# A change to a kernel

A Trainium2 kernel in raw Bass. Each change is traced through the code before it is run; then its result is given, and at the end why.

## The inputs

From the reference program:

~~~python
kernel_name = 'mk_conv_attn_hybrid_d2_conv_nhwc256_r4_683bda'
~~~

The reference program's inputs, by name, type and shape:

~~~text
x: float32 [16, 16, 16, 64]
L0_conv_Wi: float32 [64, 64]
L0_conv_bi: float32 [64]
L0_conv_Wl: float32 [64, 64]
L0_conv_bl: float32 [64]
L0_conv_Wg: float32 [64, 64]
L0_conv_bg: float32 [64]
L0_conv_Wo: float32 [64, 64]
L0_conv_bo: float32 [64]
L0_conv_gamma: float32 [64]
L0_conv_beta: float32 [64]
L1_attn_w_qkv: float32 [64, 192]
L1_attn_b_qkv: float32 [192]
L1_attn_w_proj: float32 [64, 64]
L1_attn_b_proj: float32 [64]
L1_ffn_W_gat: float32 [64, 16]
L1_ffn_att_src: float32 [4, 4]
L1_ffn_att_dst: float32 [4, 4]
L1_ffn_b_gat: float32 [16]
L1_ffn_ln_gamma: float32 [16]
L1_ffn_ln_beta: float32 [16]
L1_ffn_W1: float32 [4, 64, 128]
L1_ffn_b1: float32 [4, 128]
L1_ffn_W2: float32 [4, 128, 64]
L1_ffn_b2: float32 [4, 64]
L1_ffn_edge_index: int32 [2, 262144]
~~~

## The kernel

This version passes the check below. Parts that the changes do not touch are left out, as marked.

~~~python
from contextlib import ExitStack
import numpy as np
import concourse.bass as bass
from concourse import mybir
F32 = mybir.dt.float32
BF16 = mybir.dt.bfloat16
I32 = mybir.dt.int32
U16 = mybir.dt.uint16
ALU = mybir.AluOpType
ACT = mybir.ActivationFunctionType
AX = mybir.AxisListType
P = 128
B, HH, WW, C = 16, 16, 16, 64
U = 2
NP_ = HH * WW // U
T = B * HH * WW
COLS = T // U
CH = 512
NCH = COLS // CH
HEADS, D = 16, 4
# ... lines 21 to 25 left out
E_N = 262144
EXP = 4
FF = 128
GF = 16
PER = T // P
BUCKET = PER * T
EC = E_N // P
SEG, SEG_R = 128, 3
CAP = 184
SEG2_R = 5
L1N, L3N = EC // SEG * SEG_R * 8, 8 * SEG2_R * 8
USUAL = 160
# ... lines 38 to 43 stand in the diff
MCOLS = 4 + GF + 4 + 1
def shape_constants():
    def bf16_bits(x):
        return (np.ascontiguousarray(x, np.float32).view(np.uint32) >> 16).astype(np.uint16)
    r = np.arange(P)
    ident = np.eye(P, dtype=np.float32)
    pair = ((r[:, None] % C) // 2 == (r[None, :] % C) // 2).astype(np.float32) / (2 * HH * WW)
    mean = (r[:, None] // C == r[None, :] // C).astype(np.float32) / C
    ones3 = ((r % 32 >= 24) & (r % 32 < 27)).astype(np.float32)[:, None]
    f = np.float32
    upper = np.tile((r + 1) * f(BUCKET), (P, 1)).astype(f)
    lower = np.tile(r * f(BUCKET), (P, 1)).astype(f)
    cols = np.stack([r * BUCKET, r * PER, r % PER], 1).astype(f)
    cf = np.concatenate([ident, pair, mean, ones3, upper, lower, cols, np.tile(np.arange(PER), (P, 1)).astype(f)], 1)
    blocks = []
    for terms in (TERMS, TERMS_K):
        for g2 in range(2):
            m = np.zeros((P, P), np.float32)
            for j in range(4):
                for blk, term in enumerate(terms):
                    for d in range(D):
                        m[32 * term + 16 * g2 + D * j + d, 32 * j + blk * D + d] = 1
# ... lines 66 to 72 stand in the diff
    with ctx:
        def sb(name, shape, dt=F32):
            return ctx.enter_context(nc.sbuf_tensor(name, shape, dt))
        def sem(name):
            return ctx.enter_context(nc.semaphore(name))
        psum = ctx.enter_context(nc.psum_tensor("psum", [P, 8, CH], F32))
        ps = psum[:]
        lo = psum[:, 0:4, :].rearrange("p b c -> p (b c)")
        hi = psum[:, 4:8, :].rearrange("p b c -> p (b c)")
        cF = sb("cF", [P, 5 * P + 4 + PER])
        upper, lower = cF[:, 3 * P + 1:4 * P + 1], cF[:, 4 * P + 1:5 * P + 1]
        my_lower, my_first, my_j = (cF[:, 5 * P + 1 + n:5 * P + 2 + n] for n in range(3))
        jrow = cF[:, 5 * P + 4:5 * P + 4 + PER]
# ... lines 86 to 90 left out
        def part2(off, n, dt=F32):
            t = arena2[:, off:off + n]
            return t if dt == F32 else t.bitcast(dt)
# ... lines 94 to 98 left out
        wqkv = sb("wqkv", [P, 3 * C])
# ... lines 100 to 103 left out
        bv = sb("bv", [P, C])
        xtok = arena3[:, 0, :].rearrange("p (b c) -> p b c", b=B)
        xa = arena3[:, 1, :]
        work = sb("work", [P, 10, COLS])
        bufs = [work[:, n, :] for n in range(10)]
# ... lines 109 to 133 left out
        w2 = sb("w2", [P, EXP, C])
        b1c = sb("b1c", [P, EXP])
        b2b = sb("b2b", [P, EXP, C])
        ed = part2(0, 2048, I32)
        es = part2(2048, 2048, I32)
        key0, hl, ktmp = part2(4096, EC), part2(6144, EC, BF16).rearrange("p (s c) -> p s c", s=2), part2(8192, EC)
        high, low = part2(12800, EC, I32), arena3[:, 2, :].bitcast(I32)
        esf_ = part2(2048, EC)
# ... lines 142 to 144 left out
        cand = work[:, 7, 0:1024].rearrange("p (s q) -> p s q", s=8)
        kept2 = work[:, 7, 1024:1024 + L3N]
        upto = work[:, 8, 0:8 * CAP].rearrange("p (n b l) -> p n b l", n=4, b=2)
        excess = work[:, 8, 8 * CAP:8 * CAP + P]
        kept2_last = kept2.rearrange("p (n e) -> p n e", e=40)[:, :, 39]
        hl2 = part2(14880, EC, BF16).rearrange("p (s c) -> p s c", s=2)
        tail = work[:, 9, COLS - 1536:COLS]
        keys = work[:, 6, 0:CAP]
        dl = work[:, 6, CAP:2 * CAP]
        idx = sb("idx", [P, CAP], I32)
        idt = work[:, 5, 0:CAP].bitcast(I32)
        endf = wqkv[:, 0:CAP]
        endt = cF[0:LT, 3 * P + 1:5 * P + 1].rearrange("p (t b) -> p t b", t=2)
        over = sb("over", [P, 9])
        onehot = work[0:LT, 3:7, :].rearrange("p n (b j) -> p (n b) j", j=PER)
        onehott_all = work[:, 1:3, :].rearrange("p n c -> p (n c)")
        onehott = onehott_all[:, 0:PER * CAP // 2].bitcast(BF16).rearrange("p (b l) -> p b l", l=CAP)
        exs = work[0:LT, 0, :]
        dlb = work[:, 6, 2 * CAP:2 * CAP + CAP // 2].bitcast(BF16)
        gath = work[:, 7:10, :].rearrange("p n c -> p (n c)")[:, 0:CAP * NF].rearrange("p (l f) -> p l f", f=NF)
        ft = part2(0, 6144)[0:LT, :].rearrange("p (t f b) -> p t f b", t=2, f=NF)
        wm = part2(6144, 6400)[0:LT, :].rearrange("p (t b f) -> p t b f", t=2, f=MCOLS)
# ... lines 167 to 171 left out
        elog = part2(12544, 1024)[0:LT, :].rearrange("p (t h b) -> p t h b", t=2, h=4)
        emax = part2(13568, 1024)[0:LT, :].rearrange("p (t h b) -> p t h b", t=2, h=4)
# ... lines 174 to 177 left out
        ncl, pen4, srow = part2(17056, PER), part2(17088, PER), part2(17120, NF)
        st_den = sb("st_den", [P, PER, 4])
        hbt = ft_hbt = part2(13312, 768).rearrange("p (b u f) -> p b u f", b=B, u=U)
        oh = part2(0, (HB + LB) * HC, BF16).rearrange("p (n j c) -> p n j c", n=2, j=HB + LB)
# ... lines 182 to 187 stand in the diff
        fold = part2(12288, LB)
        dcr = part2(9728, 256).rearrange("p (b f) -> p b f", f=8)
        yb = arena3[:].rearrange("p n c -> p (n c)").rearrange("p (t e c) -> p t e c", t=B * U, e=EXP)
        fin = work[:, 0, :].rearrange("p (t c) -> p t c", c=C)
        gates = part2(1792, 128).rearrange("p (b e) -> p b e", e=EXP)
        gtok = part2(1920, 128).rearrange("p (b f) -> p b f", f=U * EXP)
# ... lines 194 to 196 left out
        hld = nc.dram_tensor("digits", [P, 2 * EC], BF16).ap()
        featd = nc.dram_tensor("node_columns", [NF, T], F32).ap()
        sumd = nc.dram_tensor("general_sums", [T, 4 + GF], F32).ap()
        GC = 8
        iota = part2(0, T)
        edi, esi = part2(T, EC, I32), part2(T + EC, EC, I32)
        edf, esf = part2(T + 2 * EC, EC), part2(T + 3 * EC, EC)
# ... lines 204 to 206 left out
        ohs = work[:, 0:8, :].rearrange("p n c -> p (n c)").bitcast(BF16).rearrange("p (c s) -> p c s", c=GC)
        pairs, absent, score, feat, prod = (work[:, 2 * n:2 * n + 2, :].rearrange("p n c -> p (n c)") for n in range(5))
        columns = work[0:NF, 0:2, :].rearrange("p n c -> p (n c)")
# ... lines 210 to 233 left out
        (ed_loaded, tab_stored, td_loaded, jp_loaded, dl_stored, dlb_loaded, fw_loaded) = (sem(n) for n in (
             "edges_loaded", "rows_stored", "td_loaded", "jp_loaded", "dl_stored", "dlb_loaded", "ffn_loaded"))
        weighed = sem("experts_weighed_by_vector")
        gates_turned, gtok_ready, scaled = (sem(n) for n in ("gates_in_token_rows", "token_gates_copied", "experts_scaled_by_scalar"))
        fold_ready, folded = sem("fold_ready"), sem("counts_folded")
        (slots_ready, slots_turned, over_ready, over_max, idx_ready, dl_turned, dl_used, hb_ready, hb_done, h_ready, h_used,
         cnt_done, f1_ready, hid_done, f2_ready, y_done) = (sem(n) for n in (
# ... lines 241 to 246 stand in the diff
             "merge_exp", "gates_done", "x2t_ready", "final_done", "onehot_done"))
        final_chain = sem("final_chain")
        own_sorted, upto_ready, upto_used = (sem(n) for n in ("own_sorted", "upto_ready", "upto_used"))
        ft_first = sem("first_half_copied")
# ... lines 251 to 257 stand in the diff
        tns_ready, exs_done = sem("chunk_staged"), sem("node_scores_copied")
        gathered = (sem("first_half_gathered"), sem("second_half_gathered"))
        pool_went_on = sem("pool_went_on")
        gch = sem("graph_chain")
        wext_done = sem("wext_done")
        class Steps:
            def __init__(self, eng, sem):
                self.eng, self.sem, self.n, self.base = eng, sem, 0, 0
            def step(self, ins):
                self.n += 1
                ins.then_inc(self.sem, 1)
            def wait(self):
                self.eng.wait_ge(self.sem, self.base + self.n)
            def link(self, ins):
                self.step(ins)
                self.wait()
# ... lines 274 to 291 left out
        def later(i, first):
            return not isinstance(i, int) or i > first
        def cs(c):
            return slice(c * CH, (c + 1) * CH)
        gt = gtok.rearrange("p b (u e) -> p (b u) e", e=EXP)
        block = ctx.enter_context(nc.Block())
        def by_node(rows, q):
            return rows[1024 * q:1024 * q + 1024, :].rearrange("(p j) f -> j p f", j=PER)
        @block.sync
        def _(sp):
# ... lines 302 to 306 left out
            for n, w in enumerate(("L0_conv_Wi", "L0_conv_Wg", "L0_conv_Wl", "L0_conv_Wo", "L1_attn_w_proj")):
                for u in range(U):
                    sp.dma_start(wbd[C * u:C * u + C, n, C * u:C * u + C], a[w]).then_inc(s_w, 16)
            for u in range(U):
                sp.dma_start(wqkv[C * u:C * u + C, :], a["L1_attn_w_qkv"]).then_inc(s_w, 16)
            sp.dma_start(cB.bitcast(U16), cb).then_inc(s_cb, 16)
            sp.wait_ge(hl_ready, 1)
            sp.dma_start(hld, hl.rearrange("p s c -> p (s c)")).then_inc(hl_stored, 16)
            sp.wait_ge(s_wo, NCH)
            for u in range(U):
                sp.dma_start(wext[C * u:C * u + C, 0:GF], a["L1_ffn_W_gat"]).then_inc(fw_loaded, 16)
                sp.dma_start(w1[C * u:C * u + C, :, :], a["L1_ffn_W1"].rearrange("e c f -> c e f")).then_inc(fw_loaded, 16)
            sp.dma_start(w2[:], a["L1_ffn_W2"].rearrange("e f c -> f e c")).then_inc(fw_loaded, 16)
            for e in range(EXP):
                sp.dma_start(b1c[:, e:e + 1], a["L1_ffn_b1"][e].rearrange("(f k) -> f k", k=1)).then_inc(fw_loaded, 16)
            for c in range(NCH):
                sp.wait_ge(s_tt, c + 1)
                cols = slice(2 * c * CH, 2 * (c + 1) * CH)
                for t in range(3):
                    for s_ in range(4):
                        sp.dma_start(stack[32 * t:32 * t + 32, s_, cols], flat_terms[32 * s_:32 * s_ + 32, t, cols]).then_inc(stacked[min(c, 1)], 16)
            sp.wait_ge(o_done, B)
            sp.dma_start(hl2.rearrange("p s c -> p (s c)"), hld).then_inc(hl_loaded, 16)
            sp.dma_start(part2(8192, 2048, U16), jpat).then_inc(jp_loaded, 16)
# ... lines 331 to 335 left out
            sp.dma_start(srow[:], tab[T - 1:T, :].broadcast_to([P, NF])).then_inc(td_loaded, 16)
            sp.wait_ge(idx_ready, 1)
            sp.dma_start(dld, dlb).then_inc(dl_stored, 16)
            sp.wait_ge(ln_out, 2 * NCH)
            sp.wait_ge(dl_stored, 16)
            for q in range(4):
                sp.dma_start(onehott[32 * q:32 * q + 32, :, :].rearrange("p b l -> p (b l)"),
                             dld[32 * q:32 * q + 32, :].rearrange("(a p) l -> a (p l)", a=1).broadcast_to([PER, PER * CAP])).then_inc(dlb_loaded, 16)
# ... lines 344 to 349 left out
        def _(pool):
            def largest():
                pool.wait_ge(over_ready, 1)
                pool.partition_all_reduce(over[:, 7:9], over[:, 5:7], P, bass.bass_isa.ReduceOp.max).then_inc(over_max, 1)
            gp = Steps(pool, pool_steps)
            def edge_keys():
                pool.wait_ge(ed_loaded, 32)
                gp.step(pool.tensor_scalar(ktmp, es, float(T - 1), float(4 * T * T), ALU.is_ge, ALU.mult))
                gp.link(pool.tensor_scalar(key0, ed, float(T), 1.0, ALU.mult, ALU.add))
                gp.step(pool.tensor_copy(esf_, es))
                gp.link(pool.tensor_tensor(key0, key0, ktmp, ALU.add))
                gp.link(pool.tensor_tensor(key0, key0, esf_, ALU.add))
                gp.link(pool.tensor_scalar(ktmp, key0, float(T * T), 1.0, ALU.is_lt, ALU.mult))
                pool.tensor_tensor(key0, key0, ktmp, ALU.mult).then_inc(keys_ready, 1)
                pool.wait_ge(keys_ready, 1)
# ... lines 365 to 372 stand in the diff
            pool.dma_start(bqk[:, :], a["L1_attn_b_qkv"][0:2 * C].rearrange("(c k) -> c k", k=1)).then_inc(s_rows, 16)
            pool.dma_start(bv[:, :], a["L1_attn_b_qkv"][2 * C:3 * C].rearrange("(k c) -> k c", k=1).broadcast_to([P, C])).then_inc(s_rows, 16)
            for n, w in enumerate(("L1_ffn_att_src", "L1_ffn_att_dst")):
                pool.dma_start(attb[:, n, :], a[w].rearrange("(a h) e -> a (h e)", a=1).broadcast_to([P, GF])).then_inc(s_rows, 16)
            for n, w in enumerate(("L1_ffn_b_gat", "L1_ffn_ln_gamma", "L1_ffn_ln_beta")):
                pool.dma_start(b16[:, n, :], a[w].rearrange("(a h) -> a h", a=1).broadcast_to([P, GF])).then_inc(s_rows, 16)
            pool.dma_start(b2b[:].rearrange("p e c -> p (e c)"), a["L1_ffn_b2"].rearrange("(a e) c -> a (e c)", a=1).broadcast_to([P, EXP * C])).then_inc(s_rows, 16)
# ... lines 380 to 387 left out
            def body(i, buf, one, two, three):
# ... lines 389 to 392 left out
                pool.tensor_copy(vstage[:, buf, :, :, 0:VW], v1[:, bass.ds(i * U, U), :, :]).then_inc(staged, 1)
            def keys_upto(pair):
# ... lines 395 to 398 left out
                for n in range(2):
                    gp.step(pool.tensor_scalar(upto[:, pair % 4, n, :], own, upper[:, 2 * pair + n:2 * pair + n + 1], None, ALU.is_le))
                gp.wait()
                pool.tensor_tensor(upto[:, pair % 4, :, :], upto[:, pair % 4, :, :],
                                   own.rearrange("p (n l) -> p n l", n=1).broadcast_to([P, 2, CAP]), ALU.mult).then_inc(upto_ready, 1)
# ... lines 404 to 412 left out
                pool.wait_ge(stacked[n], STACKED[n])
            pool.memset(rest, 0.0).then_inc(rest_zeroed, 1)
            pool.wait_ge(rest_zeroed, 1)
# ... lines 416 to 421 stand in the diff
            pool.wait_ge(idx_ready, 1)
            pool.wait_ge(tab_stored, 16)
            gather(0, LT, gathered[0])
            gather(LT, USUAL, gathered[1])
            with pool.If(longer > 0):
                gather(USUAL, CAP, rest_gathered)
# ... lines 428 to 438 stand in the diff
                pool.dma_start(esi, a["L1_ffn_edge_index"][0].rearrange("(p c) -> p c", p=P)).then_inc(ge_loaded, 16)
                pool.wait_ge(gcol_copied, 2)
                pool.dma_start(featd, columns).then_inc(gcol_stored, 16)
                pool.wait_ge(gcol_stored, 16)
                with pool.Fori(0, T // P, 1) as t:
                    pool_wait((gcounted, t + 1))
                    pool.dma_start(grow, tab[bass.ds(t * P, P), :]).then_inc(grow_loaded, 16)
                    for h in range(4):
                        pool_wait((ghead_done, t * 4 + h + 1))
                        pool.dma_start(score, featd[GF + h:GF + h + 1, :].broadcast_to([P, T])).then_inc(gscore_loaded, 16)
                        for e in range(4):
                            pool_wait((gfeat_done, t * GF + 4 * h + e + 1))
                            pool.dma_start(feat, featd[4 * h + e:4 * h + e + 1, :].broadcast_to([P, T])).then_inc(gfeat_loaded, 16)
                    pool_wait((gsum_ready, t + 1))
                    pool.dma_start(sumd[bass.ds(t * P, P), :], gsum).then_inc(gsum_stored, 16)
# ... lines 454 to 458 left out
        def _(pe):
# ... lines 460 to 469 left out
            for w in range(3):
                if w == 2:
                    pe.wait_ge(s_act, NCH)
                for c in range(NCH):
                    pe.matmul(ps[:, 4 * (w % 2) + c, :], wbd[:, w, :], xn[:, c * CH:(c + 1) * CH],
# ... lines 475 to 607 left out
            for c in range(NCH):
                pe.wait_ge(ln_out, NCH + c + 1)
                for b in range(4 * c, 4 * c + 4):
                    for u in range(U):
                        mm = pe.matmul(ps[:, u, b * NF:(b + 1) * NF], tn[C * u:C * u + C, b * P:(b + 1) * P],
                                       wext[C * u:C * u + C, :], start=True, stop=True)
            mm.then_inc(hb_ready, 1)
            pe.wait_ge(idx_ready, 1)
            for n, src in enumerate((dl, endf)):
                for t in range(2):
                    mm = pe.transpose(ps[0:LT, 6, (2 * n + t) * P:(2 * n + t + 1) * P], src[:, t * LT:(t + 1) * LT], ident)
            mm.then_inc(dl_turned, 1)
            pe.wait_ge(fw_loaded, 16 * 9)
            def up(i, e):
                n = 8 * i + 2 * e
                if e == 0:
# ... lines 624 to 629 stand in the diff
                    pe.matmul(ps[:, 4 * (e % 2) + u, :], w1[C * u:C * u + C, e, :], tns[C * u:C * u + C, :],
                              start=True, stop=True).then_inc(f1_ready, 1)
            def down(i, m):
                e, u, n = m // 2, m % 2, 8 * i + m
# ... lines 634 to 642 stand in the diff
                for c in range(HC):
                    r = slice(LB * (c % 4), LB * (c % 4) + LB)
                    mm = pe.matmul(ps[r, 7, 0:HB], oh[:, buf, HB:HB + LB, c], oh[:, buf, 0:HB, c],
                                   start=first and c < 4, stop=last and c >= HC - 4)
                mm.then_inc(h_used, 1)
            def chunk(i, first, last):
                up(i, 0)
                for m in range(8):
# ... lines 651 to 653 left out
                    count(i * 16 + 2 * m, 0, first and m == 0, False)
# ... lines 655 to 662 left out
            def turn(t):
                pe.wait_ge(gathered[t], 16 * (LT, USUAL - LT)[t])
                if t:
                    pe.wait_ge(lists_gathered, 1)
                for f in range(NF - 4):
                    mm = pe.transpose(ps[0:LT, f // 4, (f % 4) * P:(f % 4 + 1) * P], gath[:, t * LT:(t + 1) * LT, f], ident)
                mm.then_inc(ft_ready, 1)
            pe.wait_ge(y_done, 8 * NCH)
# ... lines 671 to 674 left out
            for t in range(2):
                for p in range(32):
                    for part in range(3):
                        mm = pe.matmul(ps[:, (t * 32 + p) // 16, p % 16 * 32:(p % 16 + 1) * 32],
                                       ot_all[:, p * CAP + t * LT:p * CAP + t * LT + P],
# ... lines 680 to 684 left out
            for t in range(2):
                for h in range(4):
                    mm = pe.transpose(ps[0:LT, 5 + t, h * P:(h + 1) * P], mseg[:, h, t * LT:(t + 1) * LT], ident)
# ... lines 688 to 731 left out
        def _(act):
            for n, w in enumerate(("L0_conv_bi", "L0_conv_bg", "L0_conv_bl", "L0_conv_gamma", "L0_conv_beta", "L0_conv_bo", "L1_attn_b_proj")):
                for u in range(U):
                    act.dma_start(bcol[C * u:C * u + C, n:n + 1], a[w].rearrange("(c k) -> c k", k=1)).then_inc(s_b, 16)
# ... lines 736 to 741 left out
            for c in range(NCH):
                act.wait_ge(s_z, c + 1)
                act.activation(inp[:, c * CH:(c + 1) * CH], ps[:, c, :], ACT.Silu, bias=bcol[:, BI:BI + 1]).then_inc(s_act, 1)
            for c in range(NCH):
                act.wait_ge(s_z, NCH + c + 1)
                act.activation(gate[:, c * CH:(c + 1) * CH], ps[:, 4 + c, :], ACT.Silu, bias=bcol[:, BG:BG + 1]).then_inc(s_act, 1)
            la_v = la[:].rearrange("p (n a) -> p a n", a=B)
            lb_v = lb[:].rearrange("p (a c h) -> p a h c", a=B, c=8)
            for c in range(NCH):
                act.wait_ge(s_z, 2 * NCH + c + 1)
                src = ps[:, c, :]
                act.activation(sq[:, c * CH:(c + 1) * CH], src, ACT.Sigmoid, scale=-1.0, bias=bcol[:, NBL:NBL + 1]).then_inc(s_act, 1)
# ... lines 754 to 772 left out
            act.wait_ge(s_rows, 16 * 8)
            for c in range(NCH):
                for u in range(U):
                    act.wait_ge(s_qk, 2 * c + u + 1)
                    act.activation(qkf[:, u, c * CH:(c + 1) * CH], ps[:, 4 * u + c, :], ACT.Identity, bias=bqk[:, 0:1]).then_inc(s_qkf, 1)
            def take(i, buf, s):
                act.wait_ge(ex_ready, i * 4 + s + 1)
                dst = qke[:, buf, s // 2, 2 * (s % 2):2 * (s % 2) + 2, :].rearrange("p g q -> p (g q)")
                if s < 2:
                    act.copy(dst, ps[:, 7, :]).then_inc(qke_ready, 1)
                else:
                    act.activation(dst, ps[:, 7, :], ACT.Identity, bias=ones3).then_inc(qke_ready, 1)
            def body(i, buf, one, two, three):
                for m in range(8):
                    if two:
# ... lines 788 to 791 left out
                        if m == 4:
# ... lines 793 to 795 left out
                            act.copy(ots[:, 0:2, :].rearrange("p g q -> p (g q)"), ps[:, 6, :]).then_inc(oe_done, 1)
                    if three and m % 2:
                        take(i + 1, (buf + 1) % 3, m // 2)
                if two:
                    act.wait_ge(pv_done, (i - 1) * 8 + 8)
                    act.copy(ots[:, 2:4, :].rearrange("p g q -> p (g q)"), ps[:, 6, :]).then_inc(oe_done, 1)
# ... lines 802 to 804 left out
            for c in (1, 3):
                act.wait_ge(s_ot, c + 1)
                act.copy(xc[:, cs(c)], ps[:, c, :]).then_inc(s_ote[1], 1)
            layernorm(2)
            act.wait_ge(hb_ready, 1)
            for u in range(U):
                act.copy(hbt[:, :, u, :], ps[:, u, 0:B * NF].rearrange("p (b f) -> p b f", b=B)).then_inc(hb_done, 1)
            act.wait_ge(fw_loaded, 16 * 9)
            def hidden(i, m):
                n = 8 * i + m
                if m == 0:
                    if later(i, 0):
                        act.wait_ge(f1_ready, n)
                    act.copy(tns, tn[:, bass.ds(i * CH, CH)]).then_inc(tns_ready, 1)
                act.wait_ge(f1_ready, n + 1)
                if m >= 4 or later(i, 0):
# ... lines 821 to 826 stand in the diff
            def experts(i):
                for m in range(8):
# ... lines 829 to 835 stand in the diff
                for k in range(2):
                    act.wait_ge(mg_in, n * 2 + k + 1)
                    act.activation(dtmp[k], dtmp[k], ACT.Exp).then_inc(mg_out, 1)
            act.wait_ge(ft_ready, 1)
            act.wait_ge(cnt_done, 1)
            act.copy(ft[:, 0, 0:GF + 4, :].rearrange("p f b -> p (f b)"), ps[0:LT, 0:5, :].rearrange("p b c -> p (b c)")).then_inc(ft_first, 1)
            exps(0)
            act.wait_ge(ft_ready, 2)
            act.copy(ft[:, 1, 12:20, :].rearrange("p f b -> p (f b)"), ps[0:LT, 3:5, :].rearrange("p b c -> p (b c)")).then_inc(ft_done, 1)
            for half in range(2):
                bs = slice(64 * half, 64 * half + 64)
                for t in range(2):
                    act.wait_ge(lg_done, 2 * half + t + 1)
                    act.activation(wm[:, t, bs, 0:4].rearrange("p b h -> p h b"), elog[:, t, :, bs], ACT.Exp).then_inc(lg_exp, 1)
# ... lines 850 to 856 left out
            st = [part2(1024 + 32 * n, 32) for n in range(6)]
            sc = part2(1280, 128).rearrange("p (b e) -> p b e", e=4)
            act.wait_ge(mg_in, 4)
# ... lines 860 to 866 stand in the diff
                    for e in (2, 3):
                        ins = act.mul(yb[:, t, e, :], yb[:, t, e, :], gt[:, t, e:e + 1])
                ins.then_inc(scaled, 1)
        @block.vector
        def _(v):
            def link(ins):
                chain[0] += 1
                ins.then_inc(dch, 1)
                v.wait_ge(dch, chain[0])
# ... lines 876 to 882 left out
            def rounds(first, last, n, outs, ins_):
                for r in range(first, last):
# ... lines 885 to 891 left out
            def sort_runs(first, last):
                rounds(0, SEG_R, SEG_R, [kept[:, 24 * n:24 * n + 24] for n in range(first, last)],
                       [key0[:, SEG * n:SEG * n + SEG] for n in range(first, last)])
            def sort_own(first, last):
                rounds(first, last, CAP // 8, [own], [kept])
# ... lines 897 to 900 left out
            v.tensor_tensor(xc[:].rearrange("p (b n) -> p b n", b=B), xa[:].rearrange("p (b n) -> p b n", b=B),
                            ps[:, 4, 0:B].rearrange("p (b k) -> p b k", k=1).broadcast_to([P, B, NP_]), ALU.subtract).then_inc(s_gc, 1)
# ... lines 903 to 908 left out
            v.tensor_tensor(xn[:].rearrange("p (b n) -> p b n", b=B), xc[:].rearrange("p (b n) -> p b n", b=B),
                            s16[:, 0, :].rearrange("p (b k) -> p b k", k=1).broadcast_to([P, B, NP_]), ALU.mult).then_inc(s_xn, 1)
# ... lines 911 to 913 left out
            v.tensor_single_scalar(high, ed, 5, ALU.logical_shift_right).then_inc(digits_split, 1)
            v.tensor_single_scalar(low, ed, LB - 1, ALU.bitwise_and).then_inc(digits_split, 1)
# ... lines 916 to 938 left out
            for b in range(B):
                ins = v.tensor_tensor(nat4(inp, b), xc[:].rearrange("p (h c a) -> p a h c", a=B, c=8)[:, b, :, :], per4(sq, b), ALU.add)
                if b % 4 == 3:
                    ins.then_inc(ln_in, 1)
                else:
                    chain[0] += 1
                    ins.then_inc(dch, 1)
            v.wait_ge(dch, chain[0])
            v.wait_ge(ln_in, NCH)
            def layernorm(k, out, last, aside=lambda: None):
                src = (inp, x1, x1)[k]
                for c in range(NCH):
                    v.wait_ge(ln_mean, k * NCH + c + 1)
                    v.tensor_tensor(xc[:, cs(c)], src[:, cs(c)], ps[:, c, :], ALU.subtract).then_inc(ln_cent, 1)
# ... lines 953 to 970 left out
            layernorm(1, tn, lambda c, ins: ins.then_inc(ln_out, 1), last_runs)
            sort_own(0, 4)
            for c in range(NCH):
                v.wait_ge(s_qkf, 2 * c + 2)
                full, left = (x[:, :, cs(c)].rearrange("p u (b n) -> p u b n", b=4) for x in (qkf, qkr))
# ... lines 976 to 979 left out
                v.tensor_tensor(t3, left, t2, ALU.subtract).then_inc(s_tt, 1)
            v.wait_ge(s_v, 1)
            v.wait_ge(s_rows, 16 * 8)
            v1v = v1[:].rearrange("p (b u) h v -> p b u h v", u=U)
            for u in range(U):
                for k in range(2):
                    for b in range(8):
                        ins = v.tensor_tensor(v1v[:, 8 * k + b, u, :, 0:D],
                                              ps[:, 4 * u + k, b * C:(b + 1) * C].rearrange("p (h d) -> p h d", d=D),
                                              bv[:].rearrange("p (h d) -> p h d", d=D), ALU.add)
                        if (u, k, b) != (1, 1, 7):
                            chain[0] += 1
                            ins.then_inc(dch, 1)
            v.wait_ge(dch, chain[0])
            ins.then_inc(s_v1, 1)
# ... lines 995 to 1013 left out
            def sort_bucket(first, last):
                rounds(first, last, CAP // 8, [keys], [kept2])
            def fold_scores():
                v.wait_ge(fw_loaded, 16 * 9)
                v.wait_ge(s_rows, 16 * 8)
                for n in range(2):
                    g.link(v.tensor_tensor(attt[:, n, :], wext[:, 0:GF], attb[:, n, :], ALU.mult))
                    ins = v.reduce_sum(wext[:, GF + 4 * n:GF + 4 * n + 4], attt[:, n, :].rearrange("p (h e) -> p h e", h=4), AX.X)
                    if n:
                        ins.then_inc(wext_done, 1)
                    else:
                        g.step(ins)
            def aside(i, m):
# ... lines 1027 to 1032 left out
                        if m == 5:
                            v.memset(gone[:, 3:4], 0.0).then_inc(own_sorted, 1)
                elif i < B - 3:
                    if slot_pair(i, m) is not None:
# ... lines 1037 to 1042 stand in the diff
                    n = 8 * (i - (B - 3)) + m
                    if n < 4 * SEG2_R:
                        sort_sixteens(n % 4, n // 4)
                    else:
                        sort_bucket(n - 4 * SEG2_R, n - 4 * SEG2_R + 1)
            def finish_lists():
# ... lines 1049 to 1059 left out
                g.link(v.tensor_scalar(dl[:], idt, my_first, None, ALU.subtract))
                g.link(v.tensor_scalar(endf[:], keys[:], 0.0, -1000.0, ALU.is_equal, ALU.mult))
                g.link(v.tensor_tensor(dl[:], dl[:], endf[:], ALU.add))
                g.step(v.tensor_copy(dlb, dl))
# ... lines 1064 to 1077 stand in the diff
                    for h in range(HEADS):
                        v.wait_ge(s1_ready, i * 16 + h + 1)
                        v.reduce_max(mx[:, h, :], ps[:, h % 2, :].rearrange("p (u k) -> p u k", u=U), AX.X).then_inc(mx_done, 1)
                        if h % 2 and h < HEADS - 1:
# ... lines 1082 to 1092 left out
                    for qt in range(U):
                        v.tensor_tensor(val(1, qt), val(0, qt), part(0, qt), ALU.subtract).then_inc(mxc, 1)
# ... lines 1095 to 1098 left out
                    v.tensor_tensor(part(2, 0), val(1, 0), part(1, 0), ALU.subtract).then_inc(mxc, 1)
                    v.tensor_tensor(part(2, 1), val(1, 1), part(1, 1), ALU.subtract).then_inc(mxc, 1)
# ... lines 1101 to 1104 left out
                    for b in range(2):
                        v.tensor_tensor(q2[:, 2 * b:2 * b + 2, :].rearrange("p g q -> p (g q)"), ps[:, b, :],
                                        qke[:, buf, 0, 2 * b:2 * b + 2, :].rearrange("p g q -> p (g q)"), ALU.add).then_inc(q2_ready, 1)
                    aside(i, 7)
                if two:
# ... lines 1110 to 1113 left out
                    for qt in range(U):
                        v.wait_ge(rd_done, j_ * 3 + 2 + qt)
                        ins = v.tensor_tensor(o[:, bass.ds(j_, 1), qt, :].rearrange("p a (h d) -> p (a h) d", d=D), pvv[qt][:, :, 0:D],
                                              rden[:, qt, :].rearrange("p (h k) -> p h k", k=1).broadcast_to([P, HEADS, D]), ALU.mult)
                        ins.then_inc((rd_done, o_done)[qt], 1)
# ... lines 1119 to 1129 left out
                v.scalar_tensor_tensor(x1[:, cs(c)], ps[:, c, :], bcol[:, BP:BP + 1], x1[:, cs(c)], ALU.add, ALU.add).then_inc(ln_in, 1)
            layernorm(2, tn, lambda c, ins: ins.then_inc(ln_out, 1), lambda: sort_bucket(14, 18))
            sort_bucket(18, CAP // 8)
            finish_lists()
# ... lines 1134 to 1146 stand in the diff
            v.wait_ge(hl_loaded, 16)
            for i in range(NCH):
# ... lines 1149 to 1155 stand in the diff
            heads4 = lambda t: t.rearrange("p b (h k) -> p b h k", k=1).broadcast_to([P, PER, 4, 4])
            def old_maxima():
                g.link(v.tensor_tensor(dtmp[3], st_m[:], d4, ALU.add))
                leaky(dtmp[4], dtmp[3])
            def rescale(m_new):
                g.link(v.tensor_tensor(dtmp[3], m_new, d4, ALU.add))
                leaky(dtmp[5], dtmp[3])
                v.tensor_tensor(dtmp[0], dtmp[4], dtmp[5], ALU.subtract).then_inc(mg_in, 1)
            def merge_row(n, row, counts):
                g.link(v.tensor_scalar(pen4[:], counts, 0.0, -BIG, ALU.is_le, ALU.mult))
                g.link(v.tensor_tensor(dtmp[6], row[:, GF:GF + 4].rearrange("p (b h) -> p b h", b=1).broadcast_to([P, PER, 4]),
                                       pen4[:].rearrange("p (b h) -> p b h", h=1).broadcast_to([P, PER, 4]), ALU.add))
# ... lines 1168 to 1172 left out
                v.tensor_tensor(dtmp[1], dtmp[4], dtmp[5], ALU.subtract).then_inc(mg_in, 1)
                v.wait_ge(mg_out, n * 2 + 2)
                g.step(v.tensor_copy(st_m[:], dtmp[7]))
                g.link(v.tensor_tensor(dtmp[1], dtmp[1], counts.rearrange("p (b h) -> p b h", h=1).broadcast_to([P, PER, 4]), ALU.mult))
                g.step(v.tensor_tensor(st_den[:], st_den[:], dtmp[0], ALU.mult))
                g.step(v.tensor_tensor(st_num[:].rearrange(gf, h=4), st_num[:].rearrange(gf, h=4), heads4(dtmp[0]), ALU.mult))
                g.link(v.tensor_tensor(dbig.rearrange(gf, h=4), row[:, 0:GF].rearrange("p (b h e) -> p b h e", b=1, h=4).broadcast_to([P, PER, 4, 4]),
# ... lines 1180 to 1187 left out
            g.link(v.tensor_copy(ncl[:], ps[:, 5, 0:PER]))
            merge_row(0, srow, ncl[:])
            g.step(v.memset(dcp, 0.0))
            g.step(v.memset(onehott_all[:, PER * CAP // 2:PER * CAP // 2 + P], 0.0))
            g.step(v.tensor_copy(dc[:, :, 0:4], d4))
            g.link(v.tensor_copy(dc[:, :, 4:8], st_m[:]))
            quarters = [(slice(32 * q, 32 * q + 32), q) for q in range(4)]
# ... lines 1195 to 1197 left out
            for r_, q in quarters:
                g.step(v.tensor_tensor(dcr[r_], dc[r_], dcp[r_, 0, :, q, :], ALU.subtract))
# ... lines 1200 to 1203 left out
            for r_, q in quarters:
                g.step(v.tensor_tensor(dcp[r_, 2, :, q, :], dcr[r_], dcp[r_, 1, :, q, :], ALU.subtract))
# ... lines 1206 to 1212 left out
            v.tensor_copy(exs, lo[0:LT, :]).then_inc(exs_done, 1)
            for t in range(2):
                g.step(v.tensor_copy(wm[:, t, :, 8 + GF], endt[:, t, :]))
            for t in range(2):
                v.wait_ge(gathered[t], 16 * (LT, USUAL - LT)[t])
# ... lines 1218 to 1221 left out
            for h in range(4):
                ins = v.tensor_tensor_scan(mseg[:, h, ::-1], r2[:, ::-1], fscan[:, h, ::-1], 0.0, ALU.add, ALU.max)
                if h < 3:
                    g.step(ins)
            ins.then_inc(seg_ready, 1)
            v.wait_ge(ft_ready, 2)
            v.tensor_copy(ft[:, 1, 0:12, :].rearrange("p f b -> p (f b)"), ps[0:LT, 0:3, :].rearrange("p b c -> p (b c)")).then_inc(ft_done, 1)
            v.wait_ge(ft_ready, 3)
            v.tensor_copy(ft[:, :, GF + 4:NF, :].rearrange("p t f b -> p t (f b)"), ps[0:LT, 5:7, :]).then_inc(ft_done, 1)
# ... lines 1231 to 1234 left out
            for half in range(2):
# ... lines 1236 to 1249 left out
                for t in range(2):
                    v.tensor_tensor(el[:, t], el[:, t], em[:, t], ALU.subtract).then_inc(lg_done, 1)
            for half in range(2):
# ... lines 1253 to 1256 left out
                v.wait_ge(lg_exp, 2 * half + 2)
# ... lines 1258 to 1278 left out
            with v.If(overflow(v) > 0):
# ... lines 1280 to 1283 left out
                for n, s_ in enumerate((ghead_done, gfeat_done, goh_used)):
                    v.memset(gsig[:, n:n + 1], 0.0).then_inc(s_, 1)
# ... lines 1286 to 1297 left out
                with v.Fori(0, T // P, 1) as t:
                    gg.base, gg.n = t * GSTEPS, before
                    with v.Fori(0, EC // GC, 1) as n:
                        v.wait_ge(goh_used, t * (EC // GC) + n + 1)
                        for c in range(GC):
                            v.tensor_scalar(ohd[:, c, :], iota[:, 0:P], edf[:, bass.ds(n * GC + c, 1)], None, ALU.is_equal)
                            ins = v.tensor_scalar(ohs[:, c, :], iota, esf[:, bass.ds(n * GC + c, 1)], None, ALU.is_equal)
                        ins.then_inc(goh_ready, 1)
                    v.wait_ge(goh_used, t * (EC // GC) + EC // GC + 1)
# ... lines 1307 to 1315 left out
                    for h in range(4):
# ... lines 1317 to 1321 left out
                        v.tensor_scalar(score, score, gmax, None, ALU.subtract).then_inc(glog_ready, 1)
# ... lines 1323 to 1343 left out
            row16 = lambda n: b16[:, n, :].rearrange("p (b f) -> p b f", b=1).broadcast_to([P, PER, GF])
# ... lines 1345 to 1351 left out
            g.link(v.tensor_tensor(nrm, nrm, col(st[0]).broadcast_to([P, PER, GF]), ALU.subtract))
# ... lines 1353 to 1357 left out
            g.link(v.tensor_tensor(nrm, nrm, col(st[2]).broadcast_to([P, PER, GF]), ALU.mult))
# ... lines 1359 to 1365 left out
            for f in range(EXP):
                n_e = EXP - 1 - f
                if n_e:
                    g.step(v.tensor_tensor(cm[:, :, f + 1:EXP], sc[:, :, f:f + 1].broadcast_to([P, PER, n_e]), sc[:, :, f + 1:EXP], ALU.is_ge))
                if f:
                    g.step(v.tensor_tensor(cm[:, :, 0:f], sc[:, :, f:f + 1].broadcast_to([P, PER, f]), sc[:, :, 0:f], ALU.is_gt))
# ... lines 1372 to 1375 left out
            v.tensor_tensor(sc, sc, col(st[3]).broadcast_to([P, PER, EXP]), ALU.subtract).then_inc(mg_in, 1)
# ... lines 1377 to 1380 left out
            v.tensor_tensor(gates[:], sc, col(st[4]).broadcast_to([P, PER, EXP]), ALU.mult).then_inc(gates_done, 1)
            v.wait_ge(gates_turned, 1)
            for u in range(U):
# ... lines 1384 to 1390 stand in the diff
                v.tensor_tensor(yb[:, r, 0:2, :], yb[:, r, 0:2, :],
                                gt[:, r, 0:2].rearrange("p t (e c) -> p t e c", c=1).broadcast_to([P, 8, 2, C]), ALU.mult).then_inc(weighed, 1)
            def combine(k):
                r = slice(8 * k, 8 * k + 8)
                v.wait_ge(weighed, k + 1)
                v.wait_ge(scaled, k + 1)
                v.tensor_tensor(yb[:, r, 0:2, :], yb[:, r, 0:2, :], yb[:, r, 2:4, :], ALU.add).then_inc(final_chain, 1)
                v.wait_ge(final_chain, 2 * k + 1)
                v.tensor_tensor(yb[:, r, 0, :], yb[:, r, 0, :], yb[:, r, 1, :], ALU.add).then_inc(final_chain, 1)
                v.wait_ge(final_chain, 2 * k + 2)
                v.tensor_tensor(fin[:, r, :], yb[:, r, 0, :], ps[:, k, :].rearrange("p (t c) -> p t c", c=C), ALU.add).then_inc(final_done, 1)
# ... lines 1402 to 1406 left out
def kernel(**inputs):
# ... lines 1408 to 1411 left out
    given = {**inputs, **dict(zip(("cf", "cb", "jpat"), shape_constants()))}
    for name, value in given.items():
        value = np.ascontiguousarray(value)
        arrays[f"in_{name}_dram"] = value
        args[name] = nc.dram_tensor(f"in_{name}_dram", list(value.shape), mybir.dt.from_np(value.dtype), kind="ExternalInput").ap()
    out = nc.dram_tensor("out_dram", [B, HH, WW, C], F32, kind="ExternalOutput").ap()
    build(nc, args, args["cf"], args["cb"], args["jpat"], out)
    result = run_bass_kernel_spmd(nc, [arrays], core_ids=[0])
    return result.results[0]["out_dram"]
~~~

## The check

Each version is built for the chip and then run in the instruction-level simulator with its race detector on. The run must end, and the outputs must be finite and agree with the reference within bounds. A version can fail by a data race, a semaphore race, a deadlock, NaN or inf, wrong values, a read of memory that it has not written, or a refusal by the build. The simulator fills memory that was never written with NaN and refuses most reads of bytes that still belong to an earlier tile. The race detector takes semaphore waits and drains, with what follows from them, as order. Queue order serves between TensorE's matmuls and transposes, except in the row-tile case below; on another engine it does not order a compute instruction's write after an earlier compute instruction's read, whatever the distance. It also counts as data races, when nothing orders them, two engines on one PSUM bank and 32-partition quadrant, reads included; two matmuls from different row tiles of one tiling mode into one bank and quadrant; and two Pool instructions in which different Q7 cores both read or both write the same 16 partitions, the cores being counted from each operand's start partition. A wait on an engine's compute instruction covers its earlier compute instructions. Most reads of SBUF or PSUM bytes last written under another tensor's name are refused, padding included.

## Change 1, to the kernel above

~~~diff
--- before.py
+++ after.py
@@ -38,6 +38,7 @@
 LT = CAP // 2
 NF = GF + 8
 HB, LB, HC = 128, 32, 32
+DIG = 1.0
 NBLK = EC // HC
 BIG = 1e30
 N_STORE = 4
@@ -66,7 +67,7 @@
             blocks.append(m)
     blocks.append(ident)
     cb = bf16_bits(np.concatenate(blocks, 1))
-    jpat = bf16_bits(np.tile(np.repeat(np.arange(HB), HC), (P, 1)))
+    jpat = bf16_bits(np.tile(np.repeat(DIG + np.arange(HB), HC), (P, 1)))
     return cf, cb, jpat
 def build(nc, a, cf, cb, jpat, out):
     ctx = ExitStack()
@@ -182,6 +183,12 @@
         jp = part2(8192, 2048, BF16).rearrange("p (j c) -> p j c", j=HB)
         hid = part2(10240, 2048).rearrange("p (n c) -> p n c", n=4)
         cnt = part2(12416, HB)
+        pdig = [psum[:, 6, n * 256:(n + 1) * 256].bitcast(BF16).rearrange("p (s c) -> p s c", s=2) for n in range(2)]
+        pdig_w = [psum[:, 6, n * 256:(n + 1) * 256].rearrange("p (s c) -> p s c", s=2) for n in range(2)]
+        dlt = work[0:LT, 0, 0:2 * P]
+        b2_terms = b2b[:].rearrange("p e c -> p (e c)")[:, 0:P].bitcast(BF16).rearrange("p (e c) -> p e c", e=EXP)
+        b2_ones = b2b[:].rearrange("p e c -> p (e c)")[:, P:P + 64].bitcast(BF16)
+        hl2_w = part2(14880, EC).rearrange("p (s c) -> p s c", s=2)
         tns = part2(12544, CH)
         dcp = part2(8192, 3 * 1024 // 2, BF16).rearrange("p (t b q f) -> p t b q f", t=3, q=4, f=8)
         gone = sb("gone", [P, 4])
@@ -241,6 +248,8 @@
              "slots_ready", "slots_turned", "over_ready", "over_max", "idx_ready", "dl_turned", "dl_used", "hb_ready",
              "hb_done", "h_ready", "h_used", "cnt_done", "f1_ready", "hid_done", "f2_ready", "y_done"))
         hl_ready, hl_stored, hl_loaded = sem("digits_ready"), sem("digits_stored"), sem("digits_loaded")
+        digits_staged = sem("digits_staged")
+        lists_copied, bias_chain, bias_ready = sem("list_columns_copied"), sem("bias_chain"), sem("bias_terms_ready")
         (seg_ready, ft_ready, ft_done, ex2_ready, lg_ready, lg_done, w_ready, sums_ready, mg_in, mg_out, gates_done,
          x2t_ready, final_done, oneh) = (sem(n) for n in (
              "seg_ready", "ft_ready", "ft_done", "ex2_ready", "lg_ready", "lg_done", "w_ready", "sums_ready", "merge_in",
@@ -251,7 +260,7 @@
         s_rows = sem("rows_loaded")
         digits_split = sem("digits_split")
         keys_ready, pool_steps = sem("keys_ready"), sem("pool_steps")
-        biased, lg_exp = sem("biased"), sem("weights_done")
+        lg_exp = sem("weights_done")
         rest_zeroed, rest_gathered, lists_gathered = (sem(n) for n in ("rest_zeroed", "rest_gathered", "lists_gathered"))
         vstage_zeroed = sem("vstage_zeroed")
         cand_copied = sem("slots_copied")
@@ -365,8 +374,8 @@
             def edge_digits():
                 gp.step(pool.tensor_scalar(ktmp, esf_, float(T - 1), 512.0, ALU.is_lt, ALU.mult))
                 pool.wait_ge(digits_split, 2)
-                gp.step(pool.tensor_copy(hl[:, 1, :], low))
-                gp.link(pool.tensor_copy(high.bitcast(F32), high))
+                gp.step(pool.tensor_scalar(hl[:, 1, :], low, 1.0, DIG, ALU.mult, ALU.add))
+                gp.link(pool.tensor_scalar(high.bitcast(F32), high, 1.0, DIG, ALU.mult, ALU.add))
                 pool.tensor_tensor(hl[:, 0, :], high.bitcast(F32), ktmp, ALU.add).then_inc(hl_ready, 1)
             edge_keys()
             edge_digits()
@@ -416,6 +425,8 @@
             largest()
             def gather(first, last, done):
                 for l in range(first, last):
+                    if l % 2 == 0 and 2 <= l <= 2 * NBLK:
+                        pool.wait_ge(h_ready, l // 2)
                     pool.indirect_dma_start(gath[:, l, :], None, tab, bass.IndirectOffsetOnAxis(ap=idx[:, l:l + 1], axis=0)).then_inc(done, 16)
             pool.wait_ge(many_ready, 1)
             longer = pool.value_load(many[0:1, 1:2], min_val=0, max_val=1)
@@ -428,11 +439,6 @@
                 pool.wait_ge(rest_gathered, 16 * (CAP - USUAL))
             pool.memset(over[:, 0:1], 0.0).then_inc(lists_gathered, 1)
             pool.wait_ge(s_rows, 16 * 8)
-            pool.wait_ge(y_done, 8 * NCH)
-            for k in range(4):
-                r = slice(8 * k, 8 * k + 8)
-                pool.tensor_tensor(yb[:, r, :, :], yb[:, r, :, :], b2b[:].rearrange("p (t e) c -> p t e c", t=1).broadcast_to([P, 8, EXP, C]),
-                                   ALU.add).then_inc(biased, 1)
             with pool.If(overflow(pool) > 0):
                 pool.wait_ge(gen_start, 1)
                 pool.dma_start(edi, a["L1_ffn_edge_index"][1].rearrange("(p c) -> p c", p=P)).then_inc(ge_loaded, 16)
@@ -624,6 +630,7 @@
                     pe.wait_ge(tns_ready, i + 1)
                     if i == 0:
                         pe.wait_ge(hb_done, 2)
+                        pe.wait_ge(bias_ready, 3)
                 if n >= 4:
                     pe.wait_ge(hid_done, n - 2)
                 for u in range(U):
@@ -634,9 +641,10 @@
                 pe.wait_ge(hid_done, n + 1)
                 if m >= 2 or later(i, 0):
                     pe.wait_ge(y_done, n - 1)
+                pe.matmul(ps[:, 2 + m % 2, 0:4 * C], b2_ones[0:96], b2_terms[0:96, e:e + 1, :].broadcast_to([96, 4, C]), start=True, stop=False)
                 for t in range(4):
                     mm = pe.matmul(ps[:, 2 + m % 2, t * C:(t + 1) * C], hid[:, m % 4, t * P:(t + 1) * P], w2[:, e, :],
-                                   start=True, stop=True)
+                                   start=False, stop=True)
                 mm.then_inc(f2_ready, 1)
             def count(blk, buf, first, last):
                 pe.wait_ge(h_ready, blk + 1)
@@ -821,6 +829,10 @@
                     act.wait_ge(f2_ready, n - 3)
                 act.activation(hid[:, m % 4, :], ps[:, 4 * (m // 2 % 2) + m % 2, :], ACT.Gelu, bias=b1c[:, m // 2:m // 2 + 1]).then_inc(hid_done, 1)
             ybv = yb.rearrange("p (b u) e c -> p b u e c", u=U)
+            def stage_digits(n):
+                if n > 1:
+                    act.wait_ge(h_ready, 8 * (n - 1))
+                act.copy(pdig_w[n % 2], hl2_w[:, :, n * P:(n + 1) * P]).then_inc(digits_staged, 1)
             def expert_out(i, m):
                 act.wait_ge(f2_ready, 8 * i + m + 1)
                 act.copy(ybv[:, bass.ds(i * 4, 4), m % 2, m // 2, :], ps[:, 2 + m % 2, 0:4 * C].rearrange("p (t c) -> p t c", c=C)).then_inc(y_done, 1)
@@ -829,7 +841,18 @@
                     hidden(i, m)
                     if m:
                         expert_out(i, m - 1)
+                    if m == 1 and i > 0:
+                        stage_digits(2 * i + 1)
+                    if m == 5 and i < NCH - 1:
+                        stage_digits(2 * i + 2)
                 expert_out(i, 7)
+            act.wait_ge(dl_turned, 1)
+            act.copy(endt[:].rearrange("p t b -> p (t b)"), ps[0:LT, 6, 2 * P:4 * P]).then_inc(lists_copied, 1)
+            act.copy(dlt, ps[0:LT, 6, 0:2 * P]).then_inc(lists_copied, 1)
+            act.wait_ge(lists_copied, 2)
+            act.wait_ge(hl_loaded, 16)
+            for n in range(2):
+                stage_digits(n)
             for i in range(NCH):
                 experts(i)
             def exps(n):
@@ -860,7 +883,6 @@
             act.activation(st[2], st[1], ACT.Sqrt).then_inc(mg_out, 1)
             act.wait_ge(mg_in, 5)
             act.activation(sc, sc, ACT.Exp).then_inc(mg_out, 1)
-            act.wait_ge(biased, 4)
             act.wait_ge(gtok_ready, 2)
             for k in range(N_STORE):
                 for t in range(8 * k, 8 * k + 8):
@@ -1037,6 +1059,8 @@
                         bucket_slots(slot_pair(i, m))
                     elif n == 3:
                         fold_scores()
+                    elif n == 7:
+                        split_bias()
                     elif n == 8 * (B - 5) - 1:
                         slots_end()
                 elif i >= B - 3:
@@ -1064,14 +1088,34 @@
                 g.link(v.tensor_tensor(endf[:, 0:CAP - 1], dl[:, 0:CAP - 1], dl[:, 1:CAP], ALU.not_equal))
                 v.memset(endf[:, CAP - 1:CAP], 1.0).then_inc(idx_ready, 1)
                 v.wait_ge(idx_ready, 1)
-            def one_hots():
-                v.wait_ge(dl_turned, 1)
-                v.wait_ge(dl_stored, 16)
-                g.step(v.tensor_copy(endt[:].rearrange("p t b -> p (t b)"), ps[0:LT, 6, 2 * P:4 * P]))
-                v.tensor_tensor(onehot, ps[0:LT, 6, 0:2 * P].rearrange("p (b j) -> p b j", j=1).broadcast_to([LT, 2 * P, PER]),
-                                jrow[0:LT, :].rearrange("p (b j) -> p b j", b=1).broadcast_to([LT, 2 * P, PER]), ALU.is_equal).then_inc(oneh, 1)
+            def list_one_hots(k):
+                if k == 0:
+                    v.wait_ge(lists_copied, 2)
+                    v.wait_ge(dl_stored, 16)
+                r = slice(64 * k, 64 * k + 64)
+                v.tensor_tensor(onehot[:, r, :], dlt[:, r].rearrange("p (b j) -> p b j", j=1).broadcast_to([LT, 64, PER]),
+                                jrow[0:LT, :].rearrange("p (b j) -> p b j", b=1).broadcast_to([LT, 64, PER]), ALU.is_equal).then_inc(oneh, 1)
+            def list_one_hots_by_bucket():
                 v.wait_ge(dlb_loaded, 64)
                 v.tensor_scalar(onehott, onehott, my_j, None, ALU.is_equal).then_inc(oneh, 1)
+            def split_bias():
+                v.wait_ge(s_rows, 16 * 8)
+                full = b2b[0:96].rearrange("p e c -> p (e c)")
+                first, second, third = (work[0:96, 1, 128 * n:128 * n + 128].bitcast(BF16) for n in range(3))
+                left = work[0:96, 1, 512:768]
+                v.tensor_copy(first, full).then_inc(bias_chain, 1)
+                v.wait_ge(bias_chain, 1)
+                v.tensor_tensor(left, full, first, ALU.subtract).then_inc(bias_chain, 1)
+                v.wait_ge(bias_chain, 2)
+                v.tensor_copy(second, left).then_inc(bias_chain, 1)
+                v.wait_ge(bias_chain, 3)
+                v.tensor_tensor(third, left, second, ALU.subtract).then_inc(bias_chain, 1)
+                v.wait_ge(bias_chain, 4)
+                v.memset(b2_terms[0:96], 0.0).then_inc(bias_chain, 1)
+                v.memset(b2_ones[0:96], 1.0).then_inc(bias_chain, 1)
+                v.wait_ge(bias_chain, 6)
+                for n, term in enumerate((first, second, third)):
+                    v.tensor_copy(b2_terms[32 * n:32 * n + 1].rearrange("p e c -> p (e c)"), term[32 * n:32 * n + 1]).then_inc(bias_ready, 1)
             def body(i, buf, one, two, three):
                 j_ = i - 1
                 if one:
@@ -1134,13 +1178,20 @@
             def one_hot_block(blk, buf):
                 if later(blk, 1):
                     v.wait_ge(h_used, blk - 1)
+                if blk % 8 == 0:
+                    v.wait_ge(digits_staged, blk // 8 + 1)
+                here = slice(blk % 8 * HC, blk % 8 * HC + HC)
                 for s_, (first, n) in enumerate(((0, HB), (HB, LB))):
-                    ins = v.tensor_tensor(oh[:, buf, first:first + n, :],
-                                          hl2[:, s_, bass.ds(blk * HC, HC)].rearrange("p (j c) -> p j c", j=1).broadcast_to([P, n, HC]),
-                                          jp[:, 0:n, :], ALU.is_equal)
+                    ins = v.tensor_tensor(oh[:, buf, first:first + n, :], jp[:, 0:n, :],
+                                          pdig[blk // 8 % 2][:, s_, here].rearrange("p (j c) -> p j c", j=1).broadcast_to([P, n, HC]),
+                                          ALU.is_equal)
                     ins.then_inc((oneh, h_ready)[s_], 1)
             def chunk(i):
                 for m in range(16):
+                    if m == 6:
+                        list_one_hots(i)
+                    if m == 12 and i == 1:
+                        list_one_hots_by_bucket()
                     one_hot_block(i * 16 + m, m % 2)
             v.reduce_sum(fold[:], ident.rearrange("p (q m) -> p m q", m=LB), AX.X).then_inc(fold_ready, 1)
             v.wait_ge(jp_loaded, 16)
@@ -1149,7 +1200,6 @@
                 chunk(i)
             v.wait_ge(h_used, NBLK)
             v.tensor_copy(cnt, ps[:, 7, 0:HB]).then_inc(cnt_done, 1)
-            one_hots()
             def leaky(dst, src):
                 g.link(v.scalar_tensor_tensor(dst, src, 0.2, src, ALU.mult, ALU.max))
             d4 = td[:, :, GF + 4:NF]
@@ -1384,7 +1434,7 @@
                 v.tensor_copy(gtok.rearrange("p (q b) (u e) -> p u q b e", q=4, u=U)[:, u],
                               ps[:, 4:8, u * 16:(u + 1) * 16].rearrange("p q (b e) -> p q b e", e=EXP)).then_inc(gtok_ready, 1)
             v.wait_ge(gtok_ready, 2)
-            v.wait_ge(biased, 4)
+            v.wait_ge(y_done, 8 * NCH)
             v.wait_ge(x2t_ready, 1)
             def weigh(k):
                 r = slice(8 * k, 8 * k + 8)
~~~

### Trace

1. Hunks in order.
- `DIG = 1.0`; `jpat` holds 1..128.
- New views: `pdig` (bf16) and `pdig_w` (fp32) in PSUM bank 6, `dlt` in `work[0:92,0,0:256]`, `b2_terms` and `b2_ones` inside `b2b`, `hl2_w`.
- New semaphores `digits_staged`, `lists_copied`, `bias_chain`, `bias_ready`; `biased` goes.
- Pool: both digits gain `DIG`; `gather` waits on `h_ready`; the bias add goes.
- PE: `up` waits `bias_ready` 3; `down` opens with a bias matmul and the four matmuls use `start=False`.
- ACT: `stage_digits`; copies of bank 6 into `endt` and `dlt`; the `biased` wait goes.
- DVE: `split_bias` at `n == 7`; `one_hots` is split and moved into `chunk`; `one_hot_block` reads `pdig`; the final wait becomes `y_done` 32.

2. Digits. For `ed` below `T`, `high + 1` runs 1..128, and `low + 1` runs 1..32, exact in bf16 and equal to `jp` rows 0..127 and 0..31. With `ktmp` 512 added, the value is above 512, rounds to 512 or more and matches no row. ACT copies bf16 pairs as fp32 words: `hl2_w` is [128,2,1024] words, stage n takes words 128n..128n+127, which are digits 256n..256n+255, blocks 8n..8n+7; `here` picks 32 of them. The upper half of each word is at least 1.0, so every word is a normal fp32 number. The PSUM write is a 4-byte dtype, which the Trainium skill, PSUM — Partial Sum Buffer, requires, and the DVE instruction has one PSUM input. The indexing is right.

3. Bias. `b2b` flat is 256 fp32 columns; `b2_terms` takes 0..127 (256 bf16, [4,64]) and `b2_ones` 128..191 (128 bf16). `full` is last read by the instruction behind `bias_chain` 2, and the memsets follow `bias_chain` 4. The three terms land on partitions 0, 32, 64 with the rest zero, so the K=96 matmul with ones sums them. Its `start=True` clears the bank's bits and sets columns 0..255; the four `start=False` matmuls add there. Scratch is `work[0:96,1,0:768]`; what `bufs[1]` holds during attention is in lines left out.

4. Staging waits. Does ACT overwrite a half still being read? Stage 2 waits `h_ready` 8 (blocks 0..7, half 0), stage 3 waits 16, stage 7 waits 48. DVE waits `digits_staged` 1 at block 0, 2 at block 8, 8 at block 56. ACT issues stages 0, 1, then 2 (i=0, m=5), 3, 4, 5, 6, 7 (i=3, m=1): eight in all. Overwrites of the same bytes are ordered.

5. Cycle check. Stage 2 follows `expert_out(0,4)` and needs block 7, which needs `h_used` 6 and, from m=6, `lists_copied` 2 and `dl_stored`; all come earlier. Block 16 needs stage 2, and the count of block 16 lies in chunk 1. Stage 3 (i=1, m=1) needs `h_ready` 16, which needs only counts of chunk 0. `dlb_loaded` 64 at block 28 depends on `ln_out` 8 and `dl_stored`, not on the counts. Pool's `h_ready` waits run l=2..128, values 1..64; nothing in the chunks waits on a gather. No cycle appears.

6. Bank 6 between engines. `pdig[0]` is columns 0..255 and `pdig[1]` columns 256..511 of the same bank, on all 128 partitions. The same page states that two engines on one bank and quadrant collide even at different addresses, and the check counts it as a race. The question is whether each ACT write is ordered against DVE's reads of the other half.
- Stage 0: DVE waits `digits_staged` 1 before block 0. Ordered.
- Stage 1: ACT issues `act.copy(pdig_w[1], ...)` with no wait, since `n > 1` is false. DVE, after `v.wait_ge(digits_staged, 1)`, reads `pdig[0]` for block 0 with only `jp_loaded` and `hl_loaded` before it; `later(0, 1)` is false, so no `h_used` wait applies. Nothing makes block 0 wait for `digits_staged` 2, and ACT's stage 1 waits on nothing from DVE's blocks. Block 1 is the same.
- Stage 2: ACT waits `h_ready` 8 and writes half 0 while DVE reads half 1 for blocks 8..15. Block 8 waits `digits_staged` 2 and `h_used` 7; count 6 belongs to m=3 of chunk 0, whereas stage 2 is issued at m=5 on ACT. `h_ready` 8 does not cover block 8, and block 8 does not wait for stage 2.
- Stage 7: waits `h_ready` 48 and writes half 1 while blocks 48..55 read half 0 under `digits_staged` 7.
The semaphores guard by address, not by bank. An ACT write and a DVE read of bank 6 are unordered at every stage after the first; this is a bank conflict on any schedule.

7. Other bank 6 accesses. The transposes into `ps[0:LT, 6]` end with `dl_turned`, which ACT waits on; `lists_copied` 2 orders its two reads before stage 0 writes. `dlt` is written by ACT under `work` before `list_one_hots(0)` reads it. `endt` overwrites `upper` and `lower` in `cF` earlier than before; `dl_turned` follows `idx_ready`, which comes after the list work. `onehot` covers `work[0:92,3:7]`; slot 6 holding `dl` and `dlb` is rows 192..255, written at k=3, after `dl_stored` and, through `lists_copied`, `dl_turned`. These close.

8. The `oneh` count. Before: 64 block increments plus 2, total 66. Now 64 + 4 + 1 = 69, all from DVE. No hunk alters a wait on `oneh`, and no printed line holds one. A wait for 65 or 66 would now be met during the late blocks, after `list_one_hots(3)` at block 54, so it may still cover the data; this stays undecided.

9. Removed block. Pool's `y_done` 32 wait and ACT's `biased` wait go. ACT's `mul` on `yb` follows its own `expert_out` writes; `act.wait_ge(ft_ready, 1)` comes from PE after `pe.wait_ge(y_done, 8 * NCH)`, and `gtok_ready` comes from DVE later still. DVE now waits `y_done` 32 directly. Closed.

10. Build. No new tensor is allocated and five names of semaphores change, a net gain of three. `blk % 8` needs a Python integer, and `for i in range(NCH): chunk(i)` gives one. The inputs of `split_bias` all start at partition 0; the final copies start at 0, 32, 64 on both sides. The bias matmul's moving operand is [96,4,64] with a zero step, 256 columns; the Trainium skill does not say whether TensorE accepts a zero step there.

11. Weighing. Step 6 gives a fault that is certain from printed lines: ACT's stage 1 write to bank 6 against DVE's block 0 read of bank 6. The open points, the zero-step matmul operand, the scratch in `work` slot 1 and the `oneh` count, are only possible. The forecast is a data race, a PSUM bank conflict on bank 6 between ScalarE and VectorE.

Verdict before the run: it fails with a data race (chance of passing: 10 in 100).

### Result

The version failed with a data race.

~~~text
PsumBankConflict: PSUM bank conflict (core 0): DVE READ(psum) and the earlier Activation WRITE(psum) both use PSUM bank 6, partitions 0-31, and nothing orders them: the earlier instruction is Activation instruction #324 and engine DVE is only synchronized with Activation instructions through #323.
Prior Instruction I-7412 : ACT TensorCopy out=[dt.float32@psum_set+3328:[[4096, 128], [1, 256]]] in=[dt.float32@arena2_set+15008:[[17152, 128], [1024, 2], [1, 128]]]  update:S[digits_staged]++1
Current Instruction I-9546 : DVE TensorTensor wait:S[digits_staged]>=1 out=[dt.bfloat16@arena2_set:[[34304, 128], [1, 4096]]] in=[dt.bfloat16@arena2_set+16384:[[34304, 128], [1, 4096]], dt.bfloat16@psum_set+6144:[[8192, 128], [0, 128], [1, 32]]] op=AluOpType.is_equal  update:S[onehot_done]++1
~~~

## Trying a fix

Step 6 found it: DVE's block 0, waiting only `digits_staged` 1, reads bank 6 beside Activation #324, the copy into `pdig_w[1]` (psum_set+3328), while DVE is synchronized through #323. Guarding by half repeats this later; while ScalarE writes bank 6 and VectorE reads it, a repair must alternate writer and reader of the whole bank.

~~~diff
--- before.py
+++ after.py
@@ -832,5 +832,5 @@
             def stage_digits(n):
                 if n > 1:
-                    act.wait_ge(h_ready, 8 * (n - 1))
+                    act.wait_ge(h_ready, 8 * (n - n % 2))
                 act.copy(pdig_w[n % 2], hl2_w[:, :, n * P:(n + 1) * P]).then_inc(digits_staged, 1)
             def expert_out(i, m):
@@ -838,12 +838,11 @@
                 act.copy(ybv[:, bass.ds(i * 4, 4), m % 2, m // 2, :], ps[:, 2 + m % 2, 0:4 * C].rearrange("p (t c) -> p t c", c=C)).then_inc(y_done, 1)
             def experts(i):
+                if i > 0:
+                    stage_digits(2 * i)
+                    stage_digits(2 * i + 1)
                 for m in range(8):
                     hidden(i, m)
                     if m:
                         expert_out(i, m - 1)
-                    if m == 1 and i > 0:
-                        stage_digits(2 * i + 1)
-                    if m == 5 and i < NCH - 1:
-                        stage_digits(2 * i + 2)
                 expert_out(i, 7)
             act.wait_ge(dl_turned, 1)
@@ -1179,6 +1178,6 @@
                 if later(blk, 1):
                     v.wait_ge(h_used, blk - 1)
-                if blk % 8 == 0:
-                    v.wait_ge(digits_staged, blk // 8 + 1)
+                if blk % 16 == 0:
+                    v.wait_ge(digits_staged, blk // 8 + 2)
                 here = slice(blk % 8 * HC, blk % 8 * HC + HC)
                 for s_, (first, n) in enumerate(((0, HB), (HB, LB))):
~~~

Both halves are now written together, after `h_ready` 16, 32 or 48, and DVE reads them only after `digits_staged` 2, 4, 6 or 8, so writes and reads of bank 6 alternate. The new waits should not close a cycle: `h_ready` 16i needs only chunk i-1, whose experts ACT has already issued. What could remain is an overwrite of a live slot of `work` by `dlt` or the early `onehot`, or a left-out wait on `oneh`. Chance of passing: 73 in 100.

The patched version stopped with an error in the simulator.

~~~text
RuntimeError: I-3547: start=False matmul into psum outside an open accumulation group in that PSUM bank (none started, already stopped, or the data belongs to another group): missing start=True?
~~~

### A second try, on top of the first

The bank conflict of the first try is not reported before this stop; a fault that it hid now shows, one that the first patch did not touch. I-3547 is a `start=False` matmul with no open group in its bank. Among the printed lines only `down` fits: the bias matmul opens the group over columns 0..255 with `stop=False`, then each of the four matmuls over `t` carries `stop=True`. The one for `t` 0 closes the group, so the one for `t` 1 finds it already stopped. The message does not name `t`; this is the reading that the flags give. The change set it off by turning four separate groups into one and keeping their stop flag. This repair stops only at the last member. `count` already stops only on its last matmuls.

~~~diff
--- before.py
+++ after.py
@@ -645,5 +645,5 @@
                 for t in range(4):
                     mm = pe.matmul(ps[:, 2 + m % 2, t * C:(t + 1) * C], hid[:, m % 4, t * P:(t + 1) * P], w2[:, e, :],
-                                   start=False, stop=True)
+                                   start=False, stop=t == 3)
                 mm.then_inc(f2_ready, 1)
             def count(blk, buf, first, last):
~~~

The bias matmul opens one group and `t` 3 closes it before `f2_ready` lets ACT read, and no other printed matmul enters that bank in between. Columns, waits and counts stay as they were. If the checker closed groups by column, columns 0..191 would remain open, but the message speaks of the bank. The open risks are again a live slot of `work` under `dlt` or `onehot`, and a possible left-out wait on `oneh`. Chance of passing: 77 in 100.

The patched version passed the check.

The patched version passes, in the simulator and not on a chip. The bank repair cures: ScalarE no longer fills one half while VectorE reads the other, an overlap given up. The stop repair makes the flags fit the check's group rule, and the last two runs differ in that line alone; by itself it only quiets the check. In the first forecast, "after `h_ready` 16, 32 or 48" is false of stages 0 and 1, and "only chunk i-1" omits `dl_stored` and `dlb_loaded`.

## Why change 1 failed

Two engines may not use one PSUM bank and quadrant unordered, even at disjoint columns: step 6 and the check give that rule. Before the change `one_hot_block` read `hl2` from SBUF and never touched bank 6.

The second rule is the simulator's, as its message puts it: in this kernel a `start=False` matmul must fall inside an open group of its bank, and in `down` a `stop=True` closes that group for the later ones. Before the change each of the four matmuls in `down` was a group of its own, with `start=True, stop=True`.

A chip would be harmed by the first fault whenever the two accesses overlap in time: the Trainium skill, PSUM — Partial Sum Buffer, gives `PSUM_COLLISION`, status 1004, and mostly wrong data for the reader. For the second, the same page reports no observable effect of the flag that marks a group's last matmul, so the sums should not change there (neither was run on a chip).

The trace in hindsight. Step 6 decided the first fault, naming the reported pair. Its further conflicts at stages 2 to 7 were not run: the first run stopped earlier, and the patched version no longer fills one half while the other is read.

The trace missed the second fault. Step 3 followed `start=False` through the bits but did not look at `stop=True`, which the first of the four matmuls already carried.

Step 10's zero-step operand was accepted by the build, and the patched version passes with it. Step 3 (scratch in `work` slot 1) and step 8 (`oneh`, 69 increments) rested on left-out lines; neither try touches them, and the pass settles them for the simulator alone. Step 5 checked the old staging places; the patched version issues stages 2 to 7 at the head of `experts(i)` and ends without a deadlock.

To carry over. When a change lets two engines use buffers in PSUM, compute the bank of each buffer from its offset: in two halves of one bank on the same quadrants, every access by one engine must be ordered against every access by the other, reads included. When several matmuls are merged into one accumulation group, check the stop flags as well as the start flags.
